# A change to a kernel

A Trainium2 kernel in Tile for eight cores. Each change is traced through the code before it is run; then its result is given, and at the end why.

## The inputs

From the reference program:

~~~python
kernel_name = 'mk_adaln_ffn_d1_seqx_r4_4272a4'
~~~

The reference program's inputs, by name, type and shape, before any split over the cores:

~~~text
x: bfloat16 [128, 64, 1024]
cond_128: bfloat16 [128, 128]
L0_cond_W0: bfloat16 [128, 128]
L0_cond_b0: bfloat16 [128]
L0_cond_W1: bfloat16 [128, 128]
L0_cond_b1: bfloat16 [128]
L0_cond_W2: bfloat16 [128, 8]
L0_cond_b2: bfloat16 [8]
L0_cond_weight: bfloat16 [8, 64, 64, 1]
L0_cond_bias_k: bfloat16 [8, 64]
L0_ffn_router_weight: bfloat16 [64, 1024]
L0_ffn_router_bias: bfloat16 [64]
L0_ffn_expert_bias: bfloat16 [64, 1024]
~~~

## The kernel

This version passes the check below.

~~~python
from concourse import bass, mybir
from concourse.libnrt import PhysicalAddress, get_dma_mask_from_physical, logical_to_physical_core_id
BF16 = mybir.dt.bfloat16
F32 = mybir.dt.float32
AF = mybir.ActivationFunctionType
OP = mybir.AluOpType
X = mybir.AxisListType.X
R = 8
T = 8
def input_shard_spec():
    ax = ("core_a", "core_b", "hbm")
    return {"x": (ax, None, None), "cond_128": (ax, None)}
def kernel(tc, ins, outs):
    nc = tc.nc
    PE, DVE, ACT, POOL, SP = nc.tensor, nc.vector, nc.scalar, nc.gpsimd, nc.sync
    out = outs[0]
    xr = ins["x"][:, :, :].rearrange("(t b) i h -> t (b i) h", b=2)
    outr = out[:, :, :].rearrange("(r t b) i h -> r t (b i) h", r=R, b=2)
    from contextlib import ExitStack
    with ExitStack() as es:
        cp = es.enter_context(tc.sbuf_pool(name="cp", bufs=1))
        wk = es.enter_context(tc.sbuf_pool(name="wk", bufs=2))
        ps_t = es.enter_context(tc.psum_pool(name="ps_t", bufs=2))
        ps_s = es.enter_context(tc.psum_pool(name="ps_s", bufs=4))
        ps_o = es.enter_context(tc.psum_pool(name="ps_o", bufs=2))
        first2 = cp.tile([128, 2, 1024], BF16, name="first2")
        recvt = [[cp.tile([128, 1024], BF16, name=f"recv{t}_{i}") for i in range(0 if t else 2, R - 1)] for t in range(T)]
        recv = [[r[:] for r in rr] for rr in recvt]
        recv[0] = [first2[:, 0], first2[:, 1]] + recv[0]
        xt = [cp.tile([128, 1024], BF16, name=f"xt{t}") for t in range(T)]
        ot = [cp.tile([128, 1024], BF16, name=f"ot{t}") for t in range(T)]
        cond = cp.tile([16, 128], BF16, name="cond")
        W0 = cp.tile([128, 128], BF16, name="W0")
        W1 = cp.tile([128, 128], BF16, name="W1")
        W2 = cp.tile([128, 8], BF16, name="W2")
        b0 = cp.tile([1, 128], BF16, name="b0")
        b1 = cp.tile([1, 128], BF16, name="b1")
        b2 = cp.tile([1, 8], BF16, name="b2")
        WK = cp.tile([128, 4, 64], BF16, name="WK")
        bk = cp.tile([8, 64], BF16, name="bk")
        rs9 = cp.tile([9, 64], BF16, name="rs9")
        brow0 = cp.tile([9, 2, 64], BF16, name="brow0")
        brows = cp.tile([9, T - 1, 2, 64], BF16, name="brows")
        Rn = cp.tile([128, 512], BF16, name="Rn")
        EB = cp.tile([65, 1024], BF16, name="EB")
        ident = cp.tile([128, 128], BF16, name="ident")
        later = cp.tile([1, 1024], BF16, name="later")
        delta = cp.tile([128, 16], BF16, name="delta")
        onesm = cp.tile([128, 128], BF16, name="onesm")
        ATbd = cp.tile([128, T, 2, 16, 4], BF16, name="ATbd")
        row = lambda ap: ap.rearrange("(z p) -> z p", z=1)
        ET = mybir.EngineType
        def sm(shape, dt=F32):
            return ps_s.tile(shape, dt, name="sm", tag="sm")
        def wt(shape, name, dt=F32):
            return wk.tile(shape, dt, name=name, tag=name)
        def x_half(t, g):
            pT = ps_t.tile([128, 4, 128], BF16, name="pT", tag="pT")
            for c in range(4):
                PE.transpose(pT[:, c, :], xt[t][:, (4 * g + c) * 128:(4 * g + c + 1) * 128], ident[:])
            return pT
        def x_router(xT, lo, hi, pX):
            for c in range(lo, hi):
                PE.matmul(pX[:], xT[:, c, :], RT[:, c % 4, :, c // 4], start=(c == 0), stop=(c == 7))
        halves = [(0, 512), (512, 1024)]
        cols0 = [(0, 288), (288, 576), (576, 800), (800, 1024)]
        first = cols0[2][0]
        def mix(t):
            pO = [ps_o.tile([128, 512], F32, name="pO", tag="pO") for _ in range(2)]
            if t == 0:
                pO += [sm([128, 512]) for _ in range(2)]
            for q, (lo, hi) in zip(pO, cols0 if t == 0 else halves):
                PE.matmul(q[:, 0:hi - lo], AT2(t), xt[t][:, lo:hi], start=True, stop=False)
            return pO
        def bias_row(t):
            pW = sm([65, 128])
            PE.matmul(
                pW[64:65, :], onesm[0:8, 0:1], (brows[0:8, t - 1] if t else brow0[0:8]).rearrange("p a o -> p (a o)"),
                start=True, stop=True)
            return pW
        def AT2(t):
            return ATbd[:, t].rearrange("p a o g -> p (a o g)")
        es.enter_context(tc.manual_schedule(engines={ET.PE, ET.DVE, ET.Activation, ET.SP, ET.Pool}))
        if True:
            POOL.dma_start(out=b0[:], in_=row(ins["L0_cond_b0"][:]))
            POOL.dma_start(out=b1[:], in_=row(ins["L0_cond_b1"][:]))
            DVE.memset(onesm[:], 1.0)
            DVE.memset(ident[:], 1.0)
            POOL.affine_select(ident[:], ident[:], [[-1, 128]], OP.is_equal, 0.0, base=0, channel_multiplier=1)
            POOL.dma_start(out=b2[:], in_=row(ins["L0_cond_b2"][:]))
            POOL.dma_start(out=bk[:], in_=ins["L0_cond_bias_k"][:, :])
            POOL.dma_start(out=rs9[8:9, :], in_=row(ins["L0_ffn_router_bias"][:]))
            POOL.memset(EB[64:65, :], 1.0)
            nc.scalar.preload_act_table(AF.Gelu)
            SP.dma_start(out=cond[:], in_=ins["cond_128"][:, :])
            SP.dma_start(out=W0[:], in_=ins["L0_cond_W0"][:, :])
            SP.dma_start(out=W1[:], in_=ins["L0_cond_W1"][:, :])
            SP.dma_start(out=Rn[:], in_=ins["L0_ffn_router_weight"][:, :].rearrange("e (g j) -> (e g) j", g=2))
            SP.dma_start(out=W2[:], in_=ins["L0_cond_W2"][:, :])
            for h in range(2):
                SP.dma_start(out=xt[0][:, 512 * h:512 * h + 512], in_=xr[0][:, 512 * h:512 * h + 512])
            SP.dma_start(
                out=WK[:], in_=ins["L0_cond_weight"][:, :, :, :].rearrange("k (o g) i z -> (k o) g (i z)", g=4))
            SP.dma_start(out=xt[1][:], in_=xr[1])
            SP.dma_start(out=EB[0:64, :], in_=ins["L0_ffn_expert_bias"][:, :])
            for t in range(2, T):
                SP.dma_start(out=xt[t][:], in_=xr[t])
            DVE.memset(ATbd[:], 0.0)
            DVE.memset(brow0[:], 1.0)
            DVE.memset(brows[:], 1.0)
            DVE.tensor_reduce(delta[:], ident[:].rearrange("p (k o) -> p o k", k=8), X, OP.max)
            pair = cp.tile([128, 64], BF16, name="pair")
            DVE.tensor_reduce(pair[:], ident[:].rearrange("p (e g) -> p e g", g=2), X, OP.max)
            pc = sm([128, 16], BF16)
            PE.transpose(pc[:], cond[:], ident[0:16, 0:16])
            condT = cp.tile([128, 16], BF16, name="condT")
            DVE.tensor_copy(condT[:], pc[:])
            p1 = sm([128, 16])
            PE.matmul(p1[:], b0[:], onesm[0:1, 0:16], start=True, stop=False)
            PE.matmul(p1[:], W0[:], condT[:], start=False, stop=True)
            h1 = cp.tile([128, 16], BF16, name="h1")
            ACT.activation(h1[:], p1[:], AF.Gelu)
            p2 = sm([128, 16])
            PE.matmul(p2[:], W1[:], h1[:], start=True, stop=False)
            PE.matmul(p2[:], b1[:], onesm[0:1, 0:16], start=False, stop=True)
            h2 = cp.tile([128, 16], BF16, name="h2")
            ACT.activation(h2[:], p2[:], AF.Gelu)
            nc.scalar.preload_act_table(AF.Exp)
            RT = cp.tile([128, 4, 64, 2], BF16, name="RT")
            pR = sm([128, 4, 64, 2], BF16)
            for c in range(4):
                PE.transpose(pR[:, c].rearrange("p e g -> p (e g)"), Rn[:, c * 128:(c + 1) * 128], ident[:])
            rsh = cp.tile([128, 1], F32, name="rsh")
            DVE.tensor_reduce(rsh[:], Rn[:], X, OP.add)
            rshb = cp.tile([128, 1], BF16, name="rshb")
            DVE.tensor_copy(rshb[:], rsh[:])
            p3 = sm([16, 8])
            PE.matmul(p3[:], h2[:], W2[:], start=True, stop=False)
            PE.matmul(p3[:], onesm[0:1, 0:16], b2[:], start=False, stop=True)
            DVE.tensor_copy(RT[:], pR[:])
            am = cp.tile([16, 1], F32, name="am")
            DVE.tensor_reduce(am[:], p3[:], X, OP.max, negate=True)
            ae = cp.tile([16, 8], F32, name="ae")
            asum = cp.tile([16, 1], F32, name="asum")
            ACT.activation(ae[:], p3[:], AF.Exp, bias=am[:, 0:1], accum_out=asum[:])
            xT = wt([128, 8, 128], "xT", BF16)
            pq = [pool.tile([128, 2, 128], BF16, name=n, tag=n) for pool, n in ((ps_t, "pT"), (ps_o, "pO")) for _ in range(2)]
            for c in range(8):
                PE.transpose(pq[c // 2][:, c % 2], xt[0][:, c * 128:(c + 1) * 128], ident[:])
            DVE.tensor_copy(xT[:, 0:2], pq[0][:])
            ACT.copy(xT[:, 2:4], pq[1][:])
            ACT.copy(xT[:, 4:6], pq[2][:])
            ar = cp.tile([16, 1], F32, name="ar")
            DVE.reciprocal(ar[:], asum[:])
            attr = cp.tile([16, 8, 16], BF16, name="attr")
            DVE.tensor_scalar(attr[:], ae[:].unsqueeze(2).to_broadcast([16, 8, 16]), ar[:, 0:1], None, OP.mult)
            DVE.tensor_copy(xT[:, 6:8], pq[3][:])
            pSK = ps_t.tile([8, 80], F32, name="pT", tag="pT")
            pS, pK = pSK[:, 0:64], pSK[:, 64:80]
            PE.matmul(pS, rshb[:].to_broadcast([128, 8]), pair[:], start=True, stop=True)
            pX = ps_t.tile([128, 64], F32, name="pT", tag="pT")
            x_router(xT, 0, 4, pX)
            pB = sm([128, 16])
            PE.matmul(pB[:], attr[:].rearrange("p k o -> p (k o)"), ident[0:16, 0:16], start=True, stop=True)
            ACT.copy(rs9[0:8, :], pS)
            PE.matmul(pK, attr[:, :, 0], ident[0:16, 0:16], start=True, stop=True)
            attD = cp.tile([128, 2, T, 16], BF16, name="attD")
            def spread(lo, hi):
                DVE.tensor_tensor(
                    attD[:, :, lo:hi], delta[:].unsqueeze(1).unsqueeze(1).to_broadcast([128, 2, hi - lo, 16]),
                    pB[:].rearrange("p (t a) -> p a t", a=2)[:, :, lo:hi].unsqueeze(3).to_broadcast(
                        [128, 2, hi - lo, 16]), OP.mult)
            def experts(lo, hi):
                pA = {a: sm([128, 4, hi - lo, 16]) for a in (0, 1)}
                for a in pA:
                    for g in range(4):
                        PE.matmul(
                            pA[a][64 * a:64 * a + 64, g], WK[:, g], attD[:, a, lo:hi], start=True, stop=True)
                return pA
            def experts_out(pA, lo, hi, ev):
                for a in pA:
                    h = slice(64 * a, 64 * a + 64)
                    ev[a](ATbd[h, lo:hi, a], pA[a][h].rearrange("p g t o -> p t o g"))
            spread(0, 1)
            x_router(xT, 4, 8, pX)
            pA = experts(0, 1)
            DVE.tensor_tensor(
                brow0[0:8], pK[:, 0:2].unsqueeze(2).to_broadcast([8, 2, 64]),
                bk[:].unsqueeze(1).to_broadcast([8, 2, 64]), OP.mult)
            attK = cp.tile([8, T, 2], BF16, name="attK")
            ACT.copy(attK[:], pK.rearrange("p (t a) -> p t a", a=2))
            spread(1, T)
            xR = wt([128, 64], "xR", BF16)
            ACT.copy(xR[:], pX[:])
            experts_out(pA, 0, 1, (ACT.copy, DVE.tensor_copy))
            pL = sm([128, 64])
            pL2 = ps_t.tile([128, 64], F32, name="pT", tag="pT")
            for q in (pL, pL2):
                PE.matmul(q[:], brow0[:].rearrange("p a o -> p (a o)"), rs9[:], start=True, stop=False)
            pW = bias_row(0)
            for q in (pL, pL2):
                PE.matmul(q[:], AT2(0), xR[:], start=False, stop=True)
            POOL.tensor_tensor(
                brows[0:8], attK[:, 1:T].unsqueeze(3).to_broadcast([8, T - 1, 2, 64]),
                bk[:].unsqueeze(1).unsqueeze(1).to_broadcast([8, T - 1, 2, 64]), OP.mult)
            for t in range(T):
                nxt = t + 1 < T
                if t == 0:
                    pT = x_half(1, 0)
                pO = mix(t)
                if t:
                    pW = bias_row(t)
                if t == 0:
                    L, L2 = pL, pL2
                else:
                    L = L2 = wt([128, 64], "L")
                    DVE.tensor_copy(L[:], pL[:])
                nm = wt([128, 1], "nm")
                DVE.tensor_reduce(nm[:], L[:], X, OP.max, negate=True)
                m8 = wt([128, 8], "m8")
                DVE.max(m8[:], L[:])
                p8 = wt([128, 8], "p8")
                s8 = wt([128, 1], "s8")
                ACT.activation(p8[:], m8[:], AF.Exp, bias=nm[:, 0:1], accum_out=s8[:])
                p = wt([128, 64], "p")
                ACT.activation(p[:], L2[:], AF.Exp, bias=nm[:, 0:1])
                if nxt:
                    xT = wt([128, 8, 128], "xT", BF16)
                    if t:
                        pT = x_half(t + 1, 0)
                    ACT.copy(xT[:, 0:4], pT[:])
                    if t:
                        pT = x_half(t + 1, 1)
                        ACT.copy(xT[:, 4:8], pT[:])
                lr = wt([128, 64], "lr")
                DVE.match_replace(lr[:], m8[:], L[:], -3.0e38)
                msk = wt([128, 64], "msk")
                DVE.tensor_tensor(msk[:], L[:], lr[:], OP.not_equal)
                r8 = wt([128, 1], "r8")
                DVE.reciprocal(r8[:], s8[:])
                wq = wt([128, 64], "wq", BF16)
                DVE.scalar_tensor_tensor(wq[:], p[:], r8[:, 0:1], msk[:], OP.mult, OP.mult)
                s = wt([128, 1], "s")
                DVE.tensor_reduce(s[:], p[:], X, OP.add)
                rs = wt([128, 1], "rs")
                DVE.reciprocal(rs[:], s[:])
                PE.matmul(pW[0:64, :], wq[:], ident[:], start=True, stop=True)
                wT = wt([65, 128], "wT", BF16)
                DVE.tensor_copy(wT[:], pW[:])
                ws = wt([128, 1], "ws")
                DVE.tensor_tensor(ws[:], s8[:], rs[:], OP.mult)
                if t == 0:
                    pT = x_half(1, 1)
                    ACT.copy(xT[:, 4:8], pT[:])
                    ys = []
                    for q in (0, 2, 1, 3):
                        lo, hi = cols0[q]
                        pq = pO[q][:, 0:hi - lo]
                        PE.matmul(pq, wT[:], EB[:, lo:hi], start=False, stop=True)
                        if q < 2:
                            DVE.scalar_tensor_tensor(
                                ot[t][:, lo:hi], pq, ws[:, 0:1], xt[t][:, lo:hi], OP.mult, OP.add)
                        else:
                            y = wt([128, hi - lo], f"y{q}", BF16)
                            ys.append(y)
                            ACT.activation(y[:], pq, AF.Copy, scale=ws[:, 0:1])
                    for y, (lo, hi) in zip(ys, cols0[2:]):
                        DVE.tensor_tensor(ot[t][:, lo:hi], y[:], xt[t][:, lo:hi], OP.add)
                else:
                    for h in range(2):
                        sl = slice(512 * h, 512 * h + 512)
                        PE.matmul(pO[h][:], wT[:], EB[:, sl], start=False, stop=True)
                        DVE.scalar_tensor_tensor(
                            ot[t][:, sl], pO[h][:], ws[:, 0:1], xt[t][:, sl], OP.mult, OP.add)
                if t == 0:
                    pA = experts(1, 3)
                    experts_out(pA, 1, 3, (ACT.copy, ACT.copy))
                if nxt:
                    pX = sm([128, 64])
                    x_router(xT, 0, 8, pX)
                    xR = wt([128, 64], "xR", BF16)
                    ACT.copy(xR[:], pX[:])
                    pL = sm([128, 64])
                    PE.matmul(pL[:], brows[:, t].rearrange("p a o -> p (a o)"), rs9[:], start=True, stop=False)
                    PE.matmul(pL[:], AT2(t + 1), xR[:], start=False, stop=True)
                if t == 1:
                    pA = experts(3, T)
                    experts_out(pA, 3, T, (ACT.copy, ACT.copy))
        whole = [(0, 1024)]
        def sent(t, i):
            if t == 0 and i < 3:
                return [cols0[0], cols0[1], (first, 1024)]
            if t == 0 and i == 3:
                return [(0, first), (first, 1024)]
            if 0 < t < 3 and i < 5:
                return halves
            return whole
        def groups(*senders):
            return [(g, whole[0]) for g in senders]
        shared = [
            [([0, 1], c) for c in cols0[:2] + [(first, 1024)]] + groups([2], [3], [4], [5], [6]),
            groups([0], [1], [2, 3], [4], [5, 6]),
            groups([0, 1], [2, 3], [4], [5, 6]),
            groups([0, 1, 2], [3, 4], [5, 6]),
            groups([0, 1, 2, 3], [4, 5, 6]),
            groups([0, 1, 2, 3], [4, 5, 6]),
            groups([0, 1, 2, 3, 4, 5, 6]),
            groups([0, 1, 2, 3, 4, 5, 6]),
        ]
        base = [sum(len(g) for g in shared[:t]) for t in range(T)]
        n_sems = sum(len(g) for g in shared)
        with tc.collective(
            replica_groups=[list(range(R))], shared_outs=[first2[:]] + [r[:] for rr in recvt for r in rr], sems=n_sems,
        ) as cc:
            for arm in tc.SwitchCoreId([mybir.EngineType.Pool, mybir.EngineType.SP], n=256):
                lg = arm.logical
                rank = lg % R
                par = arm.node_id_4 & 1
                root = PhysicalAddress.from_phys(logical_to_physical_core_id(lg - rank, par, trn_type="TRN2"))
                def mask_of(r):
                    src = logical_to_physical_core_id(lg - rank + r, par, trn_type="TRN2")
                    return get_dma_mask_from_physical(src, root.phys)
                near = [r for r in range(1, R) if mask_of(r) == 0xFFFF]
                far = [r for r in range(1, R) if r not in near]
                order = near[:2] + far[:3] + near[2:] + far[3:]
                if rank == 0:
                    cc.wait_entry_barrier(synchronizes=[])
                    def own(t, cols):
                        for lo, hi in cols:
                            SP.dma_start(out=outr[0, t][:, lo:hi], in_=ot[t][:, lo:hi])
                    own(0, [(0, first), (first, 1024)])
                    n0, n1 = near[:2]
                    for t in range(T):
                        if t > 2:
                            own(t, whole)
                        for k, (grp, (lo, hi)) in enumerate(shared[t]):
                            if t < 2 and k == len(shared[t]) - 1:
                                own(t + 1, halves[:1])
                            pair01 = t == 0 and grp == [0, 1]
                            cc.wait_inc(
                                cc.sems[base[t] + k],
                                sum(bin(mask_of(order[i])).count("1") for i in grp for u, v in sent(t, i)
                                    if lo <= u and v <= hi),
                                acquire=[first2[:, :, lo:hi]] if pair01 else [recv[t][i][:, lo:hi] for i in grp])
                            if pair01:
                                SP.dma_start(
                                    out=outr[n0:n1 + 1:n1 - n0, 0, :, lo:hi].rearrange("r p h -> p r h"),
                                    in_=first2[:, :, lo:hi])
                                continue
                            for i in grp:
                                SP.dma_start(out=outr[order[i], t][:, lo:hi], in_=recv[t][i][:, lo:hi])
                        if t < 2:
                            own(t + 1, halves[1:])
                else:
                    i = order.index(rank)
                    for t in range(T):
                        if t < 2 and i >= 5:
                            POOL.tensor_copy(later[:], ot[t][0:1, :])
                        for u, v in sent(t, i):
                            (k,) = [k for k, (grp, (lo, hi)) in enumerate(shared[t]) if i in grp and lo <= u and v <= hi]
                            cc.remote_dma(
                                recv[t][i][:, u:v], ot[t][:, u:v],
                                remote_sem=cc.sems[base[t] + k],
                                pid=root.pnc, routing_id=root.rid, dma_engine_mask=mask_of(rank),
                            )
~~~

## The check

Each version is built for the chip and then run in the instruction-level simulator with its race detector on. The run must end, and the outputs must be finite and agree with the reference within bounds. A version can fail by a data race, a semaphore race, a deadlock, NaN or inf, wrong values, a read of memory that it has not written, or a refusal by the build. The simulator fills memory that was never written with NaN and refuses most reads of bytes that still belong to an earlier tile. Tile gives a tile its slot at its first write; tiles of one tag take their slots in the order in which the code first writes them, while other ready work may be reordered; a deadlock over slots is found when the kernel is built.

## Change 1, to the kernel above

~~~diff
--- before.py
+++ after.py
@@ -363,3 +363,7 @@
                                 remote_sem=cc.sems[base[t] + k],
                                 pid=root.pnc, routing_id=root.rid, dma_engine_mask=mask_of(rank),
                             )
+        seen = cp.tile([1, n_sems], BF16, name="seen")
+        for t in range(T):
+            for k, (grp, (lo, hi)) in enumerate(shared[t]):
+                DVE.tensor_copy(seen[:, base[t] + k:base[t] + k + 1], recv[t][grp[-1]][0:1, lo:lo + 1])
~~~

### Trace

1. The diff has one hunk, after the `tc.collective` block and outside `SwitchCoreId`.
 - `seen = cp.tile([1, n_sems], BF16, name="seen")` adds one tile to `cp`.
 - The loops over `t` and `shared[t]` add one `DVE.tensor_copy` per group, reading one element of `recv[t][grp[-1]]` at partition 0, column `lo`, into column `base[t] + k` of `seen`.
 - No semaphore, PSUM bank or existing tag changes.

2. Counts. `shared` has 8, 5, 4, 3, 2, 2, 1 and 1 groups, so `n_sems` is 26 and `base` is 0, 8, 13, 17, 20, 22, 24, 25. First trip: t=0, k=0, `grp=[0, 1]`, `lo=0`, reading `recv[0][1][0:1, 0:1]`, which is `first2[:, 1]`, into column 0. Trip k=2 has `lo=first`, which is 576. Middle trip: t=3, k=1, `grp=[3, 4]`, reading `recv[3][4]` into column 18. Last: t=7, k=0, reading `recv[7][6]` into column 25. Is any index out of bounds? No: each row of `recv` ends with 7 entries, and column 25 is the last of 26.

3. Operand legality. Each copy is SBUF to SBUF, bf16, one partition, one element. Source and destination start at partition 0, and offsets are multiples of 2 bytes, which meets the element-size rule the Trainium skill gives for operand starts. There is one tensor input, so no pair of inputs in different quadrants arises. The tile adds 52 bytes per partition before padding, so growth is small. Neighbouring copies write distinct columns, and nothing reads `seen`.

4. Slots. `seen` has its own name in a `bufs=1` pool, and its first write is the first copy. Does it wait on another tile's release? No tile shares that tag, so no slot cycle is added.

5. Rank 0, who writes the bytes? The senders' `cc.remote_dma(recv[t][i][:, u:v], ...)` write them here. The SP arm waits on `cc.sems[base[t] + k]` with `acquire=[recv[t][i][:, lo:hi] for i in grp]`, or `first2[:, :, lo:hi]` for the pair. For t=0, k=0 the sum is over i=0 and i=1 with piece (0, 288), both full mask counts, so the wait covers the element at column 0. For t=7 all seven senders are summed. Each element read lies inside a range that a wait acquired.

6. Is the DVE copy on rank 0 ordered after the SP wait? The tiles are `shared_outs` of the collective and are named in `acquire`, so the dependency tracker has accesses to order a later reader behind. The join lines of the switch are internal to the builder and not printed. This remains a secondary doubt, not a finding. The later copy only reads, as the output DMAs do, so those two do not conflict.

7. Ranks 1 to 7, who writes the bytes? The new lines are in no arm, so every core executes all 26 copies. On rank 3, say, the arm is the `else:` branch: it runs `POOL.tensor_copy(later[:], ot[t][0:1, :])` for late positions and `cc.remote_dma(recv[t][i][:, u:v], ot[t][:, u:v], ... pid=root.pnc, routing_id=root.rid ...)`. The destination is the root core. Here `recv[t][i]` gives the address inside the root's SBUF, not in the sender's own.

8. Does anything else write the local `recv` or `first2` on a non-root core? The writes in the body go to `xt`, `ot`, constants, weights, `wk` tiles, PSUM tiles and other `cp` tiles such as `condT` and `ATbd`. There is no memset of `first2` or of any `recv` tile, and no DMA loads them. Every sender targets `root`, computed from `lg - rank`, so no rank other than 0 receives data. On seven cores the local bytes stay as the simulator's NaN fill.

9. Could the declaration `shared_outs=[first2[:]] + ...` hide this? It can satisfy the builder's check that the tile has a writer, so the build need not refuse. It moves no bytes on ranks 1 to 7. The first copy on rank 1 therefore reads `first2[0:1, 1, 0:1]` never written. This holds on every schedule, since no later write comes.

10. Does the result being unused save it? `seen` reaches no output, so the output values do not change, but the check itself counts a read of unwritten memory as a failure. The same bytes are NaN, so a NaN on the way is the other face of the same fault.

11. Weighing. The certain fault is the read on ranks 1 to 7 of receive buffers that only rank 0 ever gets filled. A missing order on rank 0 is only possible and depends on unprinted lines. Bounds, space, slots and operand rules close. The forecast is that the run stops at a read of never-written memory on a sending core.

Verdict before the run: it reads memory that it has not written, or goes out of bounds (chance of passing: 8 in 100).

### Result

The version read memory that it had not written, or went out of bounds.

~~~text
concourse.bass_interp.WorkerFailure: Worker process crashed during simulation: 5 (exit code 1), 6 (exit code 1)
Worker 5 raised RuntimeError: Attempt to read data for sbuf tensor first2_109 (id: 6) accessed memory that's uninitialized
(The other workers' errors are in this exception's `raised`, and on stderr.)
~~~

## Trying a fix

Steps 7 to 10 found this fault. `first2_109` is `first2`, which the first copy reads as `recv[0][1]`; Worker 5 raised the error, and workers 5 and 6 crashed. The reads belong in rank 0's arm, on Pool, since the switch lists Pool and SP but not DVE.

~~~diff
--- before.py
+++ after.py
@@ -310,4 +310,5 @@
         base = [sum(len(g) for g in shared[:t]) for t in range(T)]
         n_sems = sum(len(g) for g in shared)
+        seen = cp.tile([1, n_sems], BF16, name="seen")
         with tc.collective(
             replica_groups=[list(range(R))], shared_outs=[first2[:]] + [r[:] for rr in recvt for r in rr], sems=n_sems,
@@ -343,4 +344,6 @@
                                     if lo <= u and v <= hi),
                                 acquire=[first2[:, :, lo:hi]] if pair01 else [recv[t][i][:, lo:hi] for i in grp])
+                            POOL.tensor_copy(
+                                seen[:, base[t] + k:base[t] + k + 1], recv[t][grp[-1]][0:1, lo:lo + 1])
                             if pair01:
                                 SP.dma_start(
@@ -364,6 +367,2 @@
                                 pid=root.pnc, routing_id=root.rid, dma_engine_mask=mask_of(rank),
                             )
-        seen = cp.tile([1, n_sems], BF16, name="seen")
-        for t in range(T):
-            for k, (grp, (lo, hi)) in enumerate(shared[t]):
-                DVE.tensor_copy(seen[:, base[t] + k:base[t] + k + 1], recv[t][grp[-1]][0:1, lo:lo + 1])
~~~

Only rank 0 now reads its receive buffers, and each of the 26 copies follows the `wait_inc` whose `acquire` covers its element. The copy stands before the `continue`, so the pair groups keep theirs. The new risk is Pool standing at these counts in rank 0's arm if unprinted collective code still needs it there. `later` already shows a `cp` tile first written by Pool inside an arm, so the risk weighs little. Chance of passing: 85 in 100.

The patched version passed the check.

The patched version passed, which bears out that the reads on the sending ranks were the fault and that the Pool copies in rank 0's arm build and run; it was not run on a chip. The patch cures the fault. It gives up the samples on the seven sending cores, which held no received data, and moves the copies from DVE to Pool. No other printed line reads a receive buffer outside rank 0's arm.

## Why change 1 failed

A read after the join waits for the largest count over the arms, and the join pads the senders' arms to it; the padding brings no data. Before the change, only rank 0's arm read these buffers. The rule against reading unwritten memory comes from the stated check. On a chip the copies would move leftover bytes into `seen`, which no line reads, so by the code only the checker objects (not run).

The trace in hindsight. The forecast of the trace was right, and for the right cause: steps 7 and 8 decided it, by showing that every push targets the root and that no local writer exists. The patched version keeps all 26 copies on rank 0, where each waits for the count announced for its range.

Step 5 is false in "The SP arm waits on `cc.sems[base[t] + k]`": `cc.wait_inc` executes nothing here, and later accesses of the `acquire` buffers wait. Step 6's "the SP wait" repeats it. Step 6 left the join open as unprinted; the join rule above closes that, since a read after the join waits for the largest count. Step 9 guessed at the builder's check; the run reached simulation, so the build did accept the version.

To carry over. When code after a per-core switch reads a receive buffer, check on each core whether that core's own copy is ever written; a padded wait after the join brings no data to cores that only send.
